# A change to a kernel

A Trainium2 kernel in Tile. Each change is traced through the code before it is run; then its result is given, and at the end why.

## The inputs

From the reference program:

~~~python
kernel_name = 'mk_gnn_resnorm_d1_gnn_r16_0762b3'
~~~

The reference program's inputs, by name, type and shape:

~~~text
x: float32 [512, 768]
src: int32 [16896]
dst: int32 [16896]
L0_gnn_W1: float32 [768, 6144]
L0_gnn_a_src1: float32 [8, 768]
L0_gnn_a_dst1: float32 [8, 768]
L0_gnn_b1: float32 [6144]
L0_gnn_W2: float32 [6144, 768]
L0_gnn_a_src2: float32 [1, 768]
L0_gnn_a_dst2: float32 [1, 768]
L0_gnn_b2: float32 [768]
~~~

## The kernel

This version passes the check below.

~~~python
from contextlib import ExitStack
import concourse.bass as bass
import concourse.tile as tile
from concourse import mybir
from concourse._compat import with_exitstack
from concourse.masks import make_identity
F32 = mybir.dt.float32
F16 = mybir.dt.float16
BF16 = mybir.dt.bfloat16
I32 = mybir.dt.int32
U16 = mybir.dt.uint16
AF = mybir.ActivationFunctionType
ALU = mybir.AluOpType
AX = mybir.AxisListType
NEG_SLOPE = 0.2
EPS_DEN = 1e-16
EPS_LN = 1e-5
NO_EDGE = -1e30
def kernel_body(tc: tile.TileContext, *args):
    with ExitStack() as ctx:
        flags = ctx.enter_context(tc.tile_pool(name="flags", bufs=1))
        ctx.enter_context(tc.manual_schedule())
        flag = flags.tile([1, 1], I32, name="flag")
        again = gat_pass(tc, flag, *args)
        with tc.If(again != 0):
            gat_pass(tc, None, *args)
@with_exitstack
def gat_pass(
    ctx: ExitStack,
    tc: tile.TileContext,
    flag,
    x: bass.AP,
    src: bass.AP,
    dst: bass.AP,
    w1: bass.AP,
    a_src1: bass.AP,
    a_dst1: bass.AP,
    b1: bass.AP,
    w2: bass.AP,
    a_src2: bass.AP,
    a_dst2: bass.AP,
    b2: bass.AP,
    out: bass.AP,
):
    nc = tc.nc
    P = 128
    N, D = x.shape
    H = a_src1.shape[0]
    E = src.shape[0]
    NT = N // P
    DC = D // P
    HALF = D // 2
    EC = E // P
    EH = EC // 2
    HK = DC // 2
    HN = N // 2
    L, R = slice(0, HALF), slice(HALF, D)
    assert N == NT * P and NT == 4 and D == DC * P and E == EC * P and EC == 2 * EH and EH <= P
    assert N <= 512 and HALF <= 512 and DC == 2 * HK
    const = ctx.enter_context(tc.tile_pool(name="const", bufs=1))
    keep = ctx.enter_context(tc.tile_pool(name="keep", bufs=1))
    wpool = ctx.enter_context(tc.tile_pool(name="weights", bufs=1))
    hpool = ctx.enter_context(tc.tile_pool(name="hpool", bufs=2))
    small = ctx.enter_context(tc.tile_pool(name="small", bufs=4))
    qpool = ctx.enter_context(tc.tile_pool(name="qpool", bufs=4))
    counting = ExitStack()
    ohp = counting.enter_context(tc.tile_pool(name="onehot", bufs=1))
    mm = ctx.enter_context(tc.tile_pool(name="mm", bufs=5, space=bass.MemoryType.PSUM))
    tr = ctx.enter_context(tc.tile_pool(name="tr", bufs=2, space=bass.MemoryType.PSUM))
    bc = ctx.enter_context(tc.tile_pool(name="bc", bufs=1, space=bass.MemoryType.PSUM))
    def row_bcast(ap_row):
        return bass.AP(tensor=ap_row.tensor, offset=ap_row.offset, ap=[[0, P], [1, D]])
    idx_i = ohp.tile([EH, 2, 2, P], I32, name="idx_i")
    for j, v in enumerate((dst, src)):
        nc.sync.dma_start(idx_i[:, j], v.rearrange("(r c p) -> c r p", p=P, c=EH))
    def load_x():
        t_ = hpool.tile([P, NT, D], F32, name="hs")
        for t in range(NT):
            nc.sync.dma_start(t_[:, t, :], x[t * P:(t + 1) * P, :])
        return t_
    W1, W2, A = {}, {}, {}
    def load_w(W, h, slot, m):
        t1 = wpool.tile([P, HK, HALF], F32, name=f"{slot}t1")
        upper = m[:HK * P, :].rearrange("(k p) d -> p k d", p=P)
        nc.sync.dma_start(t1, upper[:, :, L])
        nc.gpsimd.dma_start(t1, upper[:, :, R], accum_op=ALU.add)
        W[h] = []
        for r in range(2):
            w = wpool.tile([P, HK, D], F32, name=f"{slot}{r}")
            for k in range(r * HK, (r + 1) * HK):
                nc.sync.dma_start(w[:, k - r * HK, :], m[k * P:(k + 1) * P, :])
            W[h].append(w)
        W[h].append(t1)
        def rest():
            nc.gpsimd.dma_start(W[h][0][:, :, R], m[HK * P:, R].rearrange("(k p) d -> p k d", p=P),
                                accum_op=ALU.add)
        return rest
    def load_w1(h, slot="w2"):
        return load_w(W1, h, slot, w1[:, h * D:(h + 1) * D])
    def load_w2(h, slot="w1"):
        return load_w(W2, h, slot, w2[h * D:(h + 1) * D, :])
    def load_a(h, a_s, a_d):
        A[h] = []
        for name, a in (("a_s", a_s), ("a_d", a_d)):
            v = wpool.tile([P, D], F32, name=name)
            nc.sync.dma_start(v, row_bcast(a))
            A[h].append(v)
    x_sb = hpool.tile([P, NT, D], F32, name="hs")
    W1[0] = [wpool.tile([P, HK, D], F32, name=f"w1{r}") for r in range(2)]
    nc.scalar.dma_start(x_sb[:, 2, :], x[2 * P:3 * P, :])
    for cols, tiles in ((L, (3,)), (R, (0, 1))):
        for r in range(2):
            nc.sync.dma_start(W1[0][r][:, :, cols],
                              w1[r * HK * P:(r + 1) * HK * P, cols].rearrange("(k p) d -> p k d", p=P))
        for t in tiles:
            nc.sync.dma_start(x_sb[:, t, :], x[t * P:(t + 1) * P, :])
    b1_rows = ohp.tile([H * DC, P], F32, name="b1_rows")
    nc.sync.dma_start(b1_rows, b1.rearrange("(j p) -> j p", p=P))
    load_a(0, a_src1[0], a_dst1[0])
    zeros = ohp.tile([P, 512], BF16, name="zeros")
    nc.vector.memset(zeros, 0.0)
    idle = bc.tile([P, 512], F32, name="bc")
    def keep_warm(n):
        for _ in range(n):
            nc.tensor.matmul(idle, zeros[:, :P], zeros, start=True, stop=True)
    keep_warm(9)
    nodes = ohp.tile([P, N], F16, name="nodes")
    nc.gpsimd.iota(nodes, pattern=[[1, N]], base=0, channel_multiplier=0,
                   allow_small_or_imprecise_dtypes=True)
    ident = const.tile([P, P], F32, name="ident")
    make_identity(nc, ident)
    eps_ln = const.tile([P, 1], F32, name="eps_ln")
    nc.vector.memset(eps_ln, EPS_LN)
    ones = const.tile([P, 1], F32, name="ones")
    nc.vector.memset(ones, 1.0)
    picks = const.tile([P, 2], F32, name="picks")
    for j in range(2):
        nc.vector.tensor_reduce(picks[:, j:j + 1], ident.rearrange("p (j k) -> p k j", k=32)[:, j, :], axis=AX.X,
                                op=ALU.add)
    far = const.tile([P, 1], F32, name="far")
    nc.vector.memset(far, -NO_EDGE)
    xT = keep.tile([P, DC, N], F32, name="xT")
    def turn_x(t):
        for ks in (range(4), range(4, DC)):
            ps = mm.tile([P, 512], F32, name="mm")
            for j, k in enumerate(ks):
                nc.tensor.transpose(ps[:, j * P:(j + 1) * P], x_sb[:, t, k * P:(k + 1) * P], ident)
            nc.scalar.copy(xT[:, ks.start:ks.stop, t * P:(t + 1) * P],
                           ps[:, :len(ks) * P].rearrange("p (k n) -> p k n", n=P))
    general = flag is None
    idx_f = ohp.tile([EH, 2, 2, P], F32, name="idx_f")
    if general:
        nc.vector.tensor_copy(idx_f, idx_i)
        idx = ohp.tile([P, 2, EC], F32, name="idx")
        psi = tr.tile([P, 512], F32, name="tr")
        for j in range(2):
            for r in range(2):
                nc.tensor.transpose(psi[:, (2 * j + r) * EH:(2 * j + r + 1) * EH], idx_f[:, j, r, :],
                                    ident[:EH, :EH])
        nc.vector.tensor_copy(idx, psi[:, :2 * EC].rearrange("p (j c) -> p j c", j=2))
    else:
        B, SLACK = 32, 10
        blocks = []
        for c in range(EC):
            m = (c + 0.5) * P * N / E
            b = int(m // B)
            lo, hi = b - (m - b * B < SLACK), b + ((b + 1) * B - m < SLACK)
            blocks.append(range(max(lo, 0), min(hi, N // B - 1) + 1))
        at = [0]
        for b in blocks:
            at.append(at[-1] + len(b))
        NB = at[EC]
        assert NB + EC <= 512 and max(map(len, blocks)) <= 2
        pick = ohp.tile([EH, NB], F32, name="pick")
        base = ohp.tile([P, NB], F32, name="base")
        lo = 0
        while lo < EC:
            hi, k = lo + 1, len(blocks[lo])
            while hi % EH and blocks[hi] == blocks[lo]:
                hi += 1
            copy = nc.vector.tensor_copy if lo < 5 * EC // 8 else nc.scalar.copy
            copy(pick[:, at[lo]:at[hi]].rearrange("p (c k) -> p c k", k=k),
                 ident[:EH, lo % EH:(hi - 1) % EH + 1].unsqueeze(2).to_broadcast([EH, hi - lo, k]))
            for j, b in enumerate(blocks[lo]):
                nc.gpsimd.memset(base[:, at[lo]:at[hi]].rearrange("p (c k) -> p c k", k=k)[:, :, j], float(b * B))
            lo = hi
        nc.vector.tensor_copy(idx_f, idx_i)
        turn_x(2)
        psi = tr.tile([P, 512], F32, name="tr")
        for r in range(2):
            cols = slice(at[r * EH], at[(r + 1) * EH])
            nc.tensor.matmul(psi[:, cols], idx_f[:, 0, r, :], pick[:, cols], start=True, stop=True)
        for r in range(2):
            nc.tensor.transpose(psi[:, NB + r * EH:NB + (r + 1) * EH], idx_f[:, 1, r, :], ident[:EH, :EH])
        rel = ohp.tile([P, NB], F16, name="rel")
        nc.vector.tensor_tensor(rel, psi[:, :NB], base, op=ALU.subtract)
        idx = ohp.tile([P, EC], F32, name="idx")
        nc.vector.tensor_copy(idx, psi[:, NB:NB + EC])
    cnt = keep.tile([P, NT, N], F32, name="cnt")
    absent = keep.tile([P, NT, N], BF16, name="absent")
    xS = keep.tile([P, 3, HK, HN], F32, name="xS")
    scr = keep.tile([P, D], BF16, name="scr")
    V = keep.tile([P, DC, 2], F32, name="V")
    al2 = keep.tile([P, 2, NT], F32, name="al2")
    own2 = keep.tile([P, NT], F32, name="own2")
    def left(aT, s):
        a11, a12 = aT[:, :HK, :HN], aT[:, HK:, :HN]
        a21, a22 = aT[:, :HK, HN:], aT[:, HK:, HN:]
        tt = nc.vector.tensor_tensor
        return dict(P1=a11, P2=a12, P3=s[:, 2], P4=a22, P5=s[:, 0], P6=s[:, 1], P7=a21), [
            lambda: tt(s[:, 0], a21, a22, op=ALU.subtract),
            lambda: tt(s[:, 1], s[:, 0], a11, op=ALU.subtract),
            lambda: tt(a21, a11, a21, op=ALU.subtract),
            lambda: tt(s[:, 2], a12, s[:, 1], op=ALU.add),
        ]
    def right(W_, slot):
        lo, hi, t1 = W_
        b11, t3, b21, b22 = lo[:, :, L], lo[:, :, R], hi[:, :, L], hi[:, :, R]
        t2, t4 = (wpool.tile([P, HK, HALF], F32, name=f"{slot}t{j}") for j in (2, 4))
        tt = nc.vector.tensor_tensor
        return dict(P1=b11, P2=b21, P3=b22, P4=t4, P5=t1, P6=t2, P7=t3), [
            lambda: tt(t2, t1, b22, op=ALU.add),
            lambda: tt(t4, t2, b21, op=ALU.add),
        ]
    def product(ps, A_, B_, p, i, start, between=None):
        for k in range(HK):
            if between and k == HK - 1:
                between()
            nc.tensor.matmul(ps[:, :HALF], A_[p][:, k, i * P:(i + 1) * P], B_[p][:, k, :],
                             start=start and k == 0, stop=k == HK - 1, skip_group_check=True)
    HS, AL, BC = {}, {}, {}
    def new_alpha(h):
        AL[h] = (small.tile([P, NT], F32, name="al_s"), small.tile([P, NT], F32, name="al_d"))
    def half_logits(h, t):
        return [lambda al=al, a=a, sign=sign: nc.vector.scalar_tensor_tensor(
            scr, HS[h][:, t, :], sign, a, op0=ALU.mult, op1=ALU.mult, accum_out=al[:, t:t + 1])
            for al, a, sign in zip(AL[h], A[h], (1.0, -1.0))]
    def logits(h, feats, t):
        for al, a, sign in zip(AL[h], A[h], (1.0, -1.0)):
            nc.vector.scalar_tensor_tensor(scr, feats[:, t, :], sign, a, op0=ALU.mult,
                                           op1=ALU.mult, accum_out=al[:, t:t + 1])
    def projection(h, XA, B_):
        HS[h] = hs = hpool.tile([P, NT, D], F32, name="hs")
        new_alpha(h)
        bank = {}
        tt = nc.vector.tensor_tensor
        def pair(p, i, start, empty):
            def multiply():
                if start:
                    bank[i] = mm.tile([P, 512], F32, name="mm")
                product(bank[i], XA, B_, p, i, start)
            return multiply, lambda: empty(i, bank[i][:, :HALF])
        steps = [
            ("P1", True, lambda i, ps: nc.scalar.copy(hs[:, 2 + i, L], ps)),
            ("P2", False, lambda i, ps: nc.scalar.copy(hs[:, i, L], ps)),
            ("P6", True, lambda i, ps: tt(hs[:, i, R], hs[:, 2 + i, L], ps, op=ALU.add)),
            ("P7", True, lambda i, ps: tt(hs[:, 2 + i, R], hs[:, i, R], ps, op=ALU.add)),
            ("P4", False, lambda i, ps: tt(hs[:, 2 + i, L], hs[:, i, R], ps, op=ALU.add)),
            ("P5", True, lambda i, ps: tt(hs[:, 2 + i, R], ps, hs[:, 2 + i, R], op=ALU.subtract)),
            ("P3", False, lambda i, ps: tt(hs[:, i, R], ps, hs[:, i, R], op=ALU.subtract)),
        ]
        return [pair(p, i, start, empty) for p, start, empty in steps for i in range(2)]
    def second(h, A_, B_):
        bank = {}
        def pair(p, i, start, acc, new):
            def multiply(between=None):
                if start:
                    bank[i] = mm.tile([P, 512], F32, name="mm")
                product(bank[i], A_, B_, p, i, start, between)
            def empty():
                a, ps = acc(i), bank[i][:, :HALF]
                if new and (h == 0 or h == H - 1 and p == "P1"):
                    nc.vector.tensor_scalar(a, ps, -1.0 if p == "P7" else 1.0, None, op0=ALU.mult)
                else:
                    nc.vector.tensor_tensor(a, a, ps, op=ALU.subtract if p == "P7" else ALU.add)
            return multiply, empty
        steps = [
            ("P1", True, lambda i: u2[:, i, :], True),
            ("P2", False, lambda i: h2[:, i, L], True),
            ("P6", True, lambda i: u2[:, i, :], False),
            ("P7", True, lambda i: h2[:, 2 + i, R], True),
            ("P4", False, lambda i: h2[:, 2 + i, L], True),
            ("P5", True, lambda i: h2[:, 2 + i, R], False),
            ("P3", False, lambda i: h2[:, i, R], True),
        ]
        return [pair(p, i, *rest) for p, *rest in steps for i in range(2)]
    load_w1(1, "w2")()
    sums1 = {name: wpool.tile([P, HK, HALF], F32, name=f"w2t{j}") for name, j in (("P6", 2), ("P4", 4))}
    for n, (r, cols) in enumerate(((0, L), (0, R), (1, R), (1, L))):
        part = w1[r * HK * P:(r + 1) * HK * P, D:2 * D][:, cols].rearrange("(k p) d -> p k d", p=P)
        for name in ("P6", "P4") if n < 3 else ("P4",):
            if n:
                nc.gpsimd.dma_start(sums1[name], part, accum_op=ALU.add)
            else:
                nc.sync.dma_start(sums1[name], part)
    b1T = const.tile([P, H * DC], F32, name="b1T")
    nb1T = const.tile([P, H * DC], F32, name="nb1T")
    def counted(t, ps):
        nc.scalar.copy(cnt[:, t, :], ps[:, :N])
        nc.scalar.activation(absent[:, t, :], ps[:, :N], AF.Relu, bias=far, scale=NO_EDGE)
    def whole_projection(h):
        HS[h] = hs = hpool.tile([P, NT, D], F32, name="hs")
        new_alpha(h)
        bank = {}
        def step(t, cols, r):
            def multiply():
                if r == 0:
                    bank[t, cols.start] = mm.tile([P, 512], F32, name="mm")
                ps = bank[t, cols.start][:, :HALF]
                for k in range(HK):
                    nc.tensor.matmul(ps, xT[:, r * HK + k, t * P:(t + 1) * P], W1[h][r][:, k, cols],
                                     start=r == 0 and k == 0, stop=r == 1 and k == HK - 1)
                if r == 1:
                    nc.scalar.copy(hs[:, t, cols], ps)
            return multiply
        groups = ((2, L), (3, L), (2, R), (3, R), (0, L), (0, R), (1, L), (1, R))
        return [step(t, cols, r) for t, cols in groups for r in range(2)]
    def spread(h):
        pool, name = (bc, "bc") if h else (tr, "tr")
        BC[h] = pool.tile([P, 512], F32, name=name)
        for t in range(NT):
            nc.tensor.transpose(BC[h][:, t * P:(t + 1) * P],
                                AL[h][0][:, t:t + 1].to_broadcast([P, P]), ident)
    def lift(h, t):
        q = qpool.tile([P, N], F32, name="q")
        nc.scalar.activation(q, BC[h][:, :N], AF.Identity, bias=AL[h][1][:, t:t + 1], scale=-1.0)
        return q
    def leak(q):
        nc.vector.scalar_tensor_tensor(q, q, NEG_SLOPE, q, op0=ALU.mult, op1=ALU.min)
    def rank(q, t):
        nmax = small.tile([P, 1], F32, name="nmax")
        nc.vector.tensor_tensor_reduce(out=q, in0=q, in1=absent[:, t, :], scale=1.0, scalar=-NO_EDGE,
                                       op0=ALU.add, op1=ALU.min, accum_out=nmax)
        nc.scalar.activation(q, q, AF.Exp, bias=nmax, scale=-1.0)
        return q
    def turn_b1():
        psb = mm.tile([P, 512], F32, name="mm")
        nc.tensor.transpose(psb[:, :H * DC], b1_rows, ident[:H * DC, :H * DC])
        nc.scalar.copy(b1T, psb[:, :H * DC])
        nc.scalar.activation(nb1T, psb[:, :H * DC], AF.Copy, scale=-1.0)
    XA, xsums = left(xT, xS)
    lo_, hi_, t1_ = W1[1]
    B1 = dict(P1=lo_[:, :, L], P2=hi_[:, :, L], P3=hi_[:, :, R], P5=t1_, P7=lo_[:, :, R], **sums1)
    items = whole_projection(0)
    again = None
    if not general:
        order = []
        for g in range(NT):
            rs = [[c for c in range(EC) if int((c + 0.5) * P * N / E) // B == b] for b in range(g * 4, g * 4 + 4)]
            while any(rs):
                order.append([r.pop(0) for r in rs if r])
        hits = {}
        for b in (b for bs in blocks for b in bs):
            hits[b] = hits.get(b, 0) + 1
        todo = dict(hits)
        cps, done = {}, 0
        od = ohp.tile([P, NB, B], BF16, name="odw", bufs=1)
        def destinations(lo, hi):
            lo, hi = at[lo], at[hi]
            nc.vector.tensor_tensor(od[:, lo:hi, :],
                                    rel[:, lo:hi].unsqueeze(2).to_broadcast([P, hi - lo, B]),
                                    nodes[:, :B].unsqueeze(1).to_broadcast([P, hi - lo, B]),
                                    op=ALU.is_equal)
        def inside():
            below = ohp.tile([P, NB], F16, name="below")
            nc.vector.tensor_scalar(below, rel, float(B), None, op0=ALU.is_lt)
            nc.vector.scalar_tensor_tensor(below, rel, 0.0, below, op0=ALU.is_ge, op1=ALU.mult, accum_out=found)
        def sources(wave):
            hot = {}
            for c in wave:
                hot[c] = ohp.tile([P, N], BF16, name="os", bufs=32)
                nc.vector.tensor_scalar(hot[c], nodes, idx[:, c:c + 1], None, op0=ALU.is_equal)
            return hot
        queues = [[] for _ in range(0, P, B)]
        def count(batch, hot, rest):
            nonlocal done
            for c, b in ((c, b) for wave in batch for c in wave for b in blocks[c]):
                queues[b * B % P // B].append((c, b, hot[c]))
            while any(queues) and (rest or all(queues) or sum(map(len, queues)) > 3):
                for c, b, h_ in [q_.pop(0) for q_ in queues if q_]:
                    t, r = b * B // P, b * B % P
                    if t not in cps:
                        pool, name = (bc, "bc") if t == 2 else (tr, "tr")
                        cps[t] = pool.tile([P, 512], F32, name=name)
                    nc.tensor.matmul(cps[t][r:r + B, :N], od[:, at[c] + b - blocks[c][0], :], h_,
                                     start=todo[b] == hits[b], stop=todo[b] == 1,
                                     tile_position=(0, r), skip_group_check=True)
                    todo[b] -= 1
            while done < NT and all(todo[b] == 0 for b in range(done * P // B, (done + 1) * P // B)):
                counted(done, cps[done])
                done += 1
        turns = {1: 3, 5: 0, 9: 1}
        keep_warm(1)
        found = const.tile([P, 1], F32, name="found")
        pst = bc.tile([P, 512], F32, name="bc")
        wholes = len(items)
        extra = {0: [inside], 2: xsums[:1], 4: [lambda: logits(0, HS[0], 2)],
                 5: [xsums[1], lambda: logits(0, HS[0], 3)], 6: [*xsums[2:], lambda: logits(0, HS[0], 0)],
                 7: [lambda: logits(0, HS[0], 1)]}
        BW = 4
        batches = [order[i:i + BW] for i in range(0, len(order), BW)]
        pos, ready, quarter = 0, 0, EC // NT
        for n, batch in enumerate(batches):
            while ready <= max(c for wave in batch for c in wave):
                destinations(ready, ready + quarter)
                ready += quarter
            if n == 3:
                nc.vector.tensor_scalar(flag, pst[:1, :1], -1.0, float(E), op0=ALU.mult, op1=ALU.add)
            hot = {c: o for wave in batch for c, o in sources(wave).items()}
            for f in extra.pop(n, []):
                f()
            want = min(((n + 1) * (wholes + 4) * BW + len(order) - 1) // len(order), wholes + 4)
            while pos < want:
                if pos == wholes:
                    pairs = projection(1, XA, B1)
                    items += [lambda p=p: (p[0](), p[1]()) for p in pairs[:4]]
                if pos in turns:
                    turn_x(turns[pos])
                items[pos]()
                pos += 1
            if n == 2:
                turn_b1()
            if n + 1 == len(batches):
                spread(0)
                q = [lift(0, t) for t in range(NT)]
                for t in range(NT - 1):
                    leak(q[t])
                for t in range(NT - 1):
                    rank(q[t], t)
            if n == 1:
                nc.tensor.matmul(pst[:1, :1], found, ones, start=True, stop=True)
            if n == 4:
                again = nc.values_load(flag[:1, :1], min_val=0, max_val=E)
            count(batch, hot, n + 1 == len(batches))
        assert not extra and pos == len(items) and done == NT
    else:
        for t in range(NT):
            ps = mm.tile([P, 512], F32, name="mm")
            for c in range(EC):
                o1 = ohp.tile([P, P], BF16, name="od", bufs=4)
                o2 = ohp.tile([P, N], BF16, name="os", bufs=32)
                nc.vector.tensor_scalar(o1, nodes[:, t * P:(t + 1) * P], idx[:, 0, c:c + 1], None,
                                        op0=ALU.is_equal)
                nc.vector.tensor_scalar(o2, nodes, idx[:, 1, c:c + 1], None, op0=ALU.is_equal)
                nc.tensor.matmul(ps[:, :N], o1, o2, start=c == 0, stop=c == EC - 1)
            counted(t, ps)
            turn_x(t)
        turn_b1()
        for f in items + xsums:
            f()
        for t in range(NT):
            logits(0, HS[0], t)
        pairs = projection(1, XA, B1)
        for m, e in pairs[:4]:
            m()
            e()
        spread(0)
        q = [lift(0, t) for t in range(NT)]
        for t in range(NT - 1):
            leak(q[t])
        for t in range(NT - 1):
            rank(q[t], t)
    counting.close()
    late = ctx.enter_context(tc.tile_pool(name="late", bufs=1))
    h2 = late.tile([P, NT, D], F32, name="h2")
    u2 = late.tile([P, 2, HALF], F32, name="u2")
    gT = late.tile([P, DC, N], F32, name="gT")
    gS = late.tile([P, 3, HK, HN], F32, name="gS")
    PT = late.tile([P, NT, N], F32, name="PT")
    pS = late.tile([P, 3, 2, HN], F32, name="pS")
    work = ctx.enter_context(tc.tile_pool(name="work", bufs=2))
    def weigh(q, t, scale=True):
        den = small.tile([P, 1], F32, name="den")
        nc.vector.scalar_tensor_tensor(q, q, 1.0, cnt[:, t, :], op0=ALU.mult, op1=ALU.mult,
                                       accum_out=den)
        rden = small.tile([P, 1], F32, name="rden")
        nc.vector.tensor_scalar(rden, den, EPS_DEN, None, op0=ALU.add)
        nc.vector.reciprocal(rden, rden)
        if scale:
            nc.vector.tensor_scalar(q, q, rden, None, op0=ALU.mult)
        return rden
    def turn(q, t):
        ps = tr.tile([P, 512], F32, name="tr")
        for s in range(NT):
            nc.tensor.transpose(ps[:, s * P:(s + 1) * P], q[:, s * P:(s + 1) * P], ident)
        nc.scalar.copy(PT[:, :, t * P:(t + 1) * P], ps[:, :N].rearrange("p (s d) -> p s d", d=P))
    parted = {}
    def turn_out(q, t):
        apart = work.tile([P, N], F32, name="nr").bitcast(U16)
        nc.scalar.copy(apart.rearrange("p (h n) -> p h n", h=2), q.bitcast(U16).rearrange("p (n h) -> p h n", h=2))
        parted[t] = work.tile([P, N], F32, name="zr", bufs=3).bitcast(U16)
        nc.sync.dma_start(parted[t].rearrange("p (j d) -> p j d", d=P), apart, transpose=True)
    def turn_in(t):
        nc.scalar.copy(PT.rearrange("p s n -> p (s n)").bitcast(U16).rearrange("p (s n h) -> p s n h", s=NT, h=2)[
            :, :, t * P:(t + 1) * P, :], parted.pop(t).rearrange("p (h s d) -> p s d h", h=2, s=NT))
    def elu(h, c, z, cols, name, spare=None):
        j = h * DC + c
        n = z.shape[-1]
        neg = work.tile([P, n], F32, name=f"n{name}")
        pos = work.tile([P, n], F32, name=f"z{name}", bufs=3 if name == "r" else 2) if spare is None else spare
        nc.scalar.activation(neg, z, AF.Relu, bias=nb1T[:, j:j + 1], scale=-1.0)
        nc.scalar.activation(pos, z, AF.Relu, bias=b1T[:, j:j + 1])
        nc.scalar.activation(neg, neg, AF.Exp, scale=-1.0)
        return lambda: nc.vector.scalar_tensor_tensor(gT[:, c, cols], neg, -1.0, pos, op0=ALU.add, op1=ALU.add)
    def aggregate(h, c):
        ps = mm.tile([P, 512], F32, name="mm")
        for s in range(NT):
            nc.tensor.matmul(ps[:, :N], HS[h][:, s, c * P:(c + 1) * P], PT[:, s, :],
                             start=(s == 0), stop=(s == NT - 1))
        return elu(h, c, ps[:, :N], slice(0, N), "r")
    near, far_ = slice(0, HN), slice(HN, N)
    def left_sums(h):
        hs = HS[h]
        a11, a12, a21, a22 = hs[:, :2, L], hs[:, 2:, L], hs[:, :2, R], hs[:, 2:, R]
        s1, s2, s4 = (gS.rearrange("p a k n -> p a (k n)")[:, j, :].rearrange("p (k n) -> p k n", k=2)
                      for j in range(3))
        tt = nc.vector.tensor_tensor
        return dict(P1=a11, P2=a12, P3=s4, P4=a22, P5=s1, P6=s2, P7=a21), [
            lambda: tt(s1, a21, a22, op=ALU.subtract),
            lambda: tt(s2, s1, a11, op=ALU.subtract),
            lambda: tt(a21, a11, a21, op=ALU.subtract),
            lambda: tt(s4, a12, s2, op=ALU.add),
        ]
    def right_sums():
        b11, b12, b21, b22 = PT[:, :2, near], PT[:, :2, far_], PT[:, 2:, near], PT[:, 2:, far_]
        t1, t2, t4 = pS[:, 0], pS[:, 1], pS[:, 2]
        tt = nc.vector.tensor_tensor
        return dict(P1=b11, P2=b21, P3=b22, P4=t4, P5=t1, P6=t2, P7=b12), [
            lambda: tt(t1, b11, b12, op=ALU.add),
            lambda: tt(t2, t1, b22, op=ALU.add),
            lambda: tt(b12, b12, b22, op=ALU.add),
            lambda: tt(t4, t2, b21, op=ALU.add),
        ]
    def mixed(h, A_, B_, fill):
        tt = nc.vector.tensor_tensor
        behind = []
        def some(n):
            for f in fill[:n]:
                f()
            del fill[:n]
        for c in range(HK):
            u = work.tile([P, HN], F32, name="u")
            w = work.tile([P, HN], F32, name="w")
            zr = work.tile([P, N], F32, name="zr", bufs=3)
            bank = {}
            def part(p, over=None):
                if over is None:
                    bank[p] = mm.tile([P, 512], F32, name="mm")
                else:
                    bank[p] = bank[over]
                for k in range(2):
                    nc.tensor.matmul(bank[p][:, :HN], A_[p][:, k, c * P:(c + 1) * P], B_[p][:, k, :],
                                     start=over is None and k == 0, stop=k == 1, skip_group_check=True)
                return bank[p][:, :HN]
            nc.scalar.copy(u, part("P1"))
            if behind:
                behind = behind[0]()
            tt(u, u, part("P6"), op=ALU.add)
            tt(w, u, part("P7"), op=ALU.add)
            for f in behind[:1]:
                f()
            near_l = elu(h, c, part("P2", over="P1"), near, "l")
            some(1)
            tt(zr[:, far_], part("P5"), w, op=ALU.subtract)
            for f in behind[1:]:
                f()
            tt(zr[:, near], u, part("P4", over="P7"), op=ALU.add)
            near_l()
            tt(u, part("P3", over="P5"), u, op=ALU.subtract)
            some(-(-len(fill) // (2 * (HK - c) - 1)))
            def others(c=c, u=u, zr=zr):
                return [elu(h, HK + c, zr, slice(0, N), "r", spare=zr), elu(h, c, u, far_, "l", spare=u)]
            behind = [others]
        return behind[0]()
    load_a(1, a_src1[1], a_dst1[1])
    AA, lsums = left_sums(0)
    BB, rsums = right_sums()
    some_logits = half_logits(1, 2)
    def give(t):
        weigh(q[t], t)
        turn_out(q[t], t)
    done = {n: (lambda n=n: pairs[n][1]()) for n in range(4, 13)}
    beside = {4: [lambda: give(0)], 5: [done[4]], 6: [done[5]], 7: [done[6], lambda: give(1)],
              8: [done[7], lambda: leak(q[3]), lambda: rank(q[3], 3), lambda: turn_in(0)], 9: [lambda: give(2), done[8]],
              10: [lambda: give(3), lambda: turn_in(1), done[9]], 11: [done[10], lsums[0]],
              12: [done[11], lambda: turn_in(2), *lsums[1:3]], 13: [done[12], lambda: turn_in(3), *rsums[:2]]}
    for n in range(4, 14):
        pairs[n][0]()
        for f in beside[n]:
            f()
        if n == 10:
            load_w2(0)()
            B2, pending = right(W2[0], "w1")
    pairs[13][1]()
    for f in rsums[2:]:
        f()
    besides = [lsums[3], *some_logits]
    for h in range(H - 1):
        if h + 2 < H:
            load_w1(h + 2)()
        else:
            A[H] = []
            for j, a in ((2, a_src2[0]), (4, a_dst2[0])):
                v = wpool.tile([P, HK, HALF], F32, name=f"w2t{j}").rearrange("p k n -> p (k n)")[:, :D]
                nc.sync.dma_start(v, row_bcast(a))
                A[H].append(v)
            last_sum = load_w2(H - 1, "w2")
        GA, gsums = left(gT, gS)
        if h + 2 < H:
            finish = mixed(h, AA, BB, besides + [p for t in ((0, 1) if h else (0, 1, 3)) for p in half_logits(h + 1, t)])
        else:
            finish = []
            for c in range(DC):
                finish.append(aggregate(h, c))
                if c:
                    finish.pop(0)()
                if c < 2:
                    logits(h + 1, HS[h + 1], c)
                else:
                    for k in ((0, 1), (2,), (3,), (4, 5))[c - 2]:
                        for v, a, sign in zip(range(2), A[H], (1.0, -1.0)):
                            nc.vector.scalar_tensor_tensor(scr, W2[H - 1][k // HK][:, k % HK, :], sign, a,
                                                           op0=ALU.mult, op1=ALU.mult, accum_out=V[:, k, v:v + 1])
        besides = []
        if h + 2 < H:
            load_a(h + 2, a_src1[h + 2], a_dst1[h + 2])
        pairs = second(h, GA, B2)
        for m, _ in pairs[:2]:
            m()
        pairs[0][1]()
        for f in finish:
            f()
        gsums[0]()
        pairs[1][1]()
        gsums[1]()
        if pending:
            pending.pop(0)()
        spread(h + 1)
        pairs[2][0]()
        gsums[2]()
        pairs[3][0]()
        gsums[3]()
        if pending:
            pending.pop(0)()
        pairs[2][1]()
        pairs[3][1]()
        last = h + 2 == H
        q = [lift(h + 1, 0)]
        for n in range(2, 7):
            (m0, e0), (m1, e1) = pairs[2 * n:2 * n + 2]
            m0()
            if not last:
                m1()
            if n < 6:
                leak(q[n - 2])
                rank(q[n - 2], n - 2)
            if n < 5:
                q.append(lift(h + 1, n - 1))
            if last:
                if n > 3:
                    turn(q[n - 4], n - 4)
                if n == 6:
                    weigh(q[3], 3)
                m1(lambda: turn(q[3], 3) if n == 6 else None)
            if not last and n == 6:
                turn_in(0)
                weigh(q[2], 2)
                turn_out(q[2], 2)
            e0()
            if last and 2 < n < 6:
                weigh(q[n - 3], n - 3)
            if not last and 3 < n < 6:
                weigh(q[n - 4], n - 4)
                turn_out(q[n - 4], n - 4)
            if not last and n == 6:
                weigh(q[3], 3)
                turn_out(q[3], 3)
                load_w2(h + 1)()
            e1()
        if h + 2 < H:
            B_, sums = right(W1[h + 2], "w2")
            pairs = projection(h + 2, XA, B_)
            for n in range(14):
                pairs[n][0]()
                if n == 0:
                    turn_in(1)
                    B2, sums2 = right(W2[h + 1], "w1")
                if n in (1, 3):
                    sums[n // 2]()
                if n == 1:
                    AA, sums3 = left_sums(h + 1) if h + 3 < H else (None, [])
                pairs[n][1]()
                if n in (2, 4):
                    turn_in(1 + n // 2)
                if n == 5 and h + 3 < H:
                    BB, sums3 = right_sums()
                if 1 <= n < 9 and h + 3 < H:
                    sums3.pop(0)()
                if n in (9, 10):
                    sums2.pop(0)()
                if n in (11, 13):
                    logits(h + 2, HS[h + 2], 2 + (n - 11) // 2)
        else:
            last_sum()
            B2, sums2 = right(W2[H - 1], "w1")
    xr = load_x()
    b2_bc = wpool.tile([P, HK, D], F32, name="w10")[:, 0, :]
    nc.sync.dma_start(b2_bc, row_bcast(b2))
    AL[H] = (al2[:, 0, :], al2[:, 1, :])
    GA, gsums = left(gT, gS)
    finish = []
    parts = [(h2[:, 2 + i, L], i, ALU.add) for i in range(2)] + [
        (h2[:, j + i, R], i, ALU.subtract) for j in (2, 0) for i in range(2)]
    def fold(parts):
        for part, i, op in parts:
            nc.vector.tensor_tensor(part, part, u2[:, i, :], op=op)
    for c in range(DC):
        finish.append(aggregate(H - 1, c))
        if c:
            finish.pop(0)()
        if c == 0:
            fold(parts)
        elif c < 5:
            logits(H, h2, c - 1)
        if c in (2, 4):
            sums2.pop(0)()
    rows = tr.tile([P, 512], F32, name="tr")
    nc.vector.memset(rows, 0.0)
    def add_rows(lhsT, rhs, j, cols, start, stop):
        nc.tensor.matmul(rows[32 * j:32 * j + 2, cols], lhsT, rhs, start=start, stop=stop,
                         tile_position=(0, 32 * j), skip_group_check=True)
    every = slice(0, N)
    pairs = second(H - 1, GA, B2)
    pairs[0][0]()
    for c in range(4):
        add_rows(V[:, c, :], gT[:, c, :], c, every, True, c == 3)
    pairs[1][0]()
    pairs[0][1]()
    finish.pop(0)()
    for c in (4, 5):
        add_rows(V[:, c, :], gT[:, c, :], c - 4, every, False, True)
    for t in range(NT):
        add_rows(al2[:, :, t], ident, 2, slice(t * P, (t + 1) * P), False, t == NT - 1)
    row2 = work.tile([P, N], F32, name="nr")
    nc.scalar.copy(row2, rows[:, :N])
    gsums[0]()
    gsums[1]()
    pairs[1][1]()
    pairs[2][0]()
    BC[H] = bc.tile([P, 512], F32, name="bc")
    nc.tensor.matmul(BC[H][:, :N], picks[:, 0:1].to_broadcast([P, P]), row2, start=True, stop=True)
    own = tr.tile([P, 512], F32, name="tr")
    for t in range(NT):
        nc.tensor.matmul(own[:, t:t + 1], row2[:, t * P:(t + 1) * P], picks[:, 1:2], start=True, stop=True)
    gsums[2]()
    pairs[3][0]()
    gsums[3]()
    nc.vector.tensor_copy(own2, own[:, :NT])
    AL[H] = (None, own2)
    pairs[2][1]()
    pairs[3][1]()
    q, rden = [lift(H, 0)], []
    for n in range(2, 7):
        (m0, e0), (m1, e1) = pairs[2 * n:2 * n + 2]
        m0()
        m1()
        if n < 6:
            leak(q[n - 2])
            rank(q[n - 2], n - 2)
        if n < 5:
            q.append(lift(H, n - 1))
        if n < 6:
            e0()
        if n > 2:
            rden.append(weigh(q[n - 3], n - 3, scale=False))
            if n > 4:
                turn_in(n - 5)
            turn_out(q[n - 3], n - 3)
        if n == 6:
            fold(parts[2:4])
            e0()
        e1()
        if n == 2:
            fold(parts[:2])
    fold(parts[4:])
    def bias(t):
        nc.vector.tensor_tensor(xr[:, t, :], xr[:, t, :], b2_bc, op=ALU.add)
    bias(0)
    y = hpool.tile([P, NT, D], F32, name="hs")
    for t in range(NT):
        edges = (0, HALF, D) if t + 1 < NT else (0, HALF, HALF + 2 * P, D)
        parts = [slice(a, b) for a, b in zip(edges, edges[1:])]
        st = small.tile([P, len(parts), nc.vector.BN_STATS_DIM], F32, name=f"st{len(parts)}")
        for g, cols in enumerate(parts):
            ps = mm.tile([P, 512], F32, name="mm")
            for s in (2, 3, 0, 1):
                nc.tensor.matmul(ps[:, :cols.stop - cols.start], PT[:, s, t * P:(t + 1) * P], h2[:, s, cols],
                                 start=(s == 2), stop=(s == 1))
            if t < 2 and g == 0:
                turn_in(2 + t)
            nc.vector.scalar_tensor_tensor(y[:, t, cols], ps[:, :cols.stop - cols.start], rden[t], xr[:, t, cols],
                                           op0=ALU.mult, op1=ALU.add)
            nc.vector.bn_stats(st[:, g, :], y[:, t, cols])
            if g == 0 and t + 1 < NT:
                bias(t + 1)
        mv = small.tile([P, nc.vector.BN_AGGR_DIM], F32, name="mv")
        nc.vector.bn_aggr(mv, st)
        rstd = small.tile([P, 1], F32, name="rstd")
        nc.scalar.activation(rstd, mv[:, 1:2], AF.Sqrt, bias=eps_ln)
        nc.vector.reciprocal(rstd, rstd)
        halves = ((slice(0, D), nc.sync),) if t + 1 < NT else ((L, nc.sync), (R, nc.scalar))
        for cols, queue in halves:
            nc.vector.tensor_scalar(y[:, t, cols], y[:, t, cols], mv[:, 0:1], rstd, op0=ALU.subtract, op1=ALU.mult)
            queue.dma_start(out[t * P:(t + 1) * P, cols], y[:, t, cols])
    return again
_INS = ['x', 'src', 'dst', 'L0_gnn_W1', 'L0_gnn_a_src1', 'L0_gnn_a_dst1', 'L0_gnn_b1',
        'L0_gnn_W2', 'L0_gnn_a_src2', 'L0_gnn_a_dst2', 'L0_gnn_b2']
_OUTS = [((512, 768), 'float32')]
def kernel(**inputs):
    import numpy as _np
    import concourse.bacc as _bacc
    import concourse.tile as _tile
    from concourse import mybir as _mybir
    from concourse.bass_utils import run_bass_kernel_spmd as _run
    nc = _bacc.Bacc("TRN2", target_bir_lowering=False, num_devices=1)
    arrays, args = {}, []
    for name in _INS:
        a = _np.ascontiguousarray(inputs[name])
        arrays[f"in_{name}_dram"] = a
        args.append(nc.dram_tensor(f"in_{name}_dram", a.shape, _mybir.dt.from_np(a.dtype), kind="ExternalInput").ap())
    for i, (shape, dtype) in enumerate(_OUTS):
        dt = _mybir.dt.from_np(_np.dtype(dtype))
        args.append(nc.dram_tensor(f"out_{i}_dram", shape, dt, kind="ExternalOutput").ap())
    with _tile.TileContext(nc) as tc:
        kernel_body(tc, *args)
    r = _run(nc, [arrays], core_ids=[0])
    got = tuple(r.results[0][f"out_{i}_dram"] for i in range(len(_OUTS)))
    return got[0]
~~~

## The check

Each version is built for the chip and then run in the instruction-level simulator with its race detector on. The run must end, and the outputs must be finite and agree with the reference within bounds. A version can fail by a data race, a semaphore race, a deadlock, NaN or inf, wrong values, a read of memory that it has not written, or a refusal by the build. The simulator fills memory that was never written with NaN and refuses most reads of bytes that still belong to an earlier tile. Tile gives a tile its slot at its first write; tiles of one tag take their slots in the order in which the code first writes them, while other ready work may be reordered; a deadlock over slots is found when the kernel is built. The race detector takes semaphore waits and drains, with what follows from them, as order. Queue order serves between TensorE's matmuls and transposes, except in the row-tile case below; on another engine it does not order a compute instruction's write after an earlier compute instruction's read, whatever the distance. It also counts as data races, when nothing orders them, two engines on one PSUM bank and 32-partition quadrant, reads included; two matmuls from different row tiles of one tiling mode into one bank and quadrant; and two Pool instructions in which different Q7 cores both read or both write the same 16 partitions, the cores being counted from each operand's start partition. A wait on an engine's compute instruction covers its earlier compute instructions. Most reads of SBUF or PSUM bytes last written under another tensor's name are refused, padding included.

## Change 1, to the kernel above

~~~diff
--- before.py
+++ after.py
@@ -65,9 +65,10 @@
     qpool = ctx.enter_context(tc.tile_pool(name="qpool", bufs=4))
     counting = ExitStack()
     ohp = counting.enter_context(tc.tile_pool(name="onehot", bufs=1))
-    mm = ctx.enter_context(tc.tile_pool(name="mm", bufs=5, space=bass.MemoryType.PSUM))
     tr = ctx.enter_context(tc.tile_pool(name="tr", bufs=2, space=bass.MemoryType.PSUM))
     bc = ctx.enter_context(tc.tile_pool(name="bc", bufs=1, space=bass.MemoryType.PSUM))
+    mm = counting.enter_context(tc.tile_pool(name="mm0", bufs=3, space=bass.MemoryType.PSUM))
+    held = counting.enter_context(tc.tile_pool(name="held", bufs=2, space=bass.MemoryType.PSUM))
     def row_bcast(ap_row):
         return bass.AP(tensor=ap_row.tensor, offset=ap_row.offset, ap=[[0, P], [1, D]])
     idx_i = ohp.tile([EH, 2, 2, P], I32, name="idx_i")
@@ -107,15 +108,31 @@
             A[h].append(v)
     x_sb = hpool.tile([P, NT, D], F32, name="hs")
     W1[0] = [wpool.tile([P, HK, D], F32, name=f"w1{r}") for r in range(2)]
-    nc.scalar.dma_start(x_sb[:, 2, :], x[2 * P:3 * P, :])
-    for cols, tiles in ((L, (3,)), (R, (0, 1))):
-        for r in range(2):
-            nc.sync.dma_start(W1[0][r][:, :, cols],
-                              w1[r * HK * P:(r + 1) * HK * P, cols].rearrange("(k p) d -> p k d", p=P))
-        for t in tiles:
-            nc.sync.dma_start(x_sb[:, t, :], x[t * P:(t + 1) * P, :])
+    def block(m, r, cols):
+        return m[r * HK * P:(r + 1) * HK * P, cols].rearrange("(k p) d -> p k d", p=P)
+    w1_0 = w1[:, :D]
+    for r, cols in enumerate((L, R)):
+        nc.scalar.dma_start(x_sb[:, :2, cols], x[:2 * P, cols].rearrange("(t p) d -> p t d", p=P))
+        nc.sync.dma_start(W1[0][r][:, :, L], block(w1_0, r, L))
+    for t in (2, 3):
+        nc.sync.dma_start(x_sb[:, t, :], x[t * P:(t + 1) * P, :])
     b1_rows = ohp.tile([H * DC, P], F32, name="b1_rows")
     nc.sync.dma_start(b1_rows, b1.rearrange("(j p) -> j p", p=P))
+    W1[0].append(wpool.tile([P, HK, HALF], F32, name="w1t1"))
+    nc.sync.dma_start(W1[0][2], block(w1_0, 0, L))
+    for r in (1, 0):
+        nc.sync.dma_start(W1[0][r][:, :, R], block(w1_0, r, R))
+    def sums_by_dma(W_, m, slot):
+        lo_, hi_, t1_ = W_
+        t2, t4 = (wpool.tile([P, HK, HALF], F32, name=f"{slot}t{j}") for j in (2, 4))
+        for t_, cols in ((t2, R), (t4, L)):
+            nc.sync.dma_start(t_, block(m, 1, cols))
+        def additions():
+            nc.gpsimd.dma_start(t2, t1_, accum_op=ALU.add)
+            nc.gpsimd.dma_start(t4, t2, accum_op=ALU.add)
+        return dict(P1=lo_[:, :, L], P2=hi_[:, :, L], P3=hi_[:, :, R], P4=t4, P5=t1_, P6=t2,
+                    P7=lo_[:, :, R]), additions
+    B0, additions0 = sums_by_dma(W1[0], w1_0, "w1")
     load_a(0, a_src1[0], a_dst1[0])
     zeros = ohp.tile([P, 512], BF16, name="zeros")
     nc.vector.memset(zeros, 0.0)
@@ -140,13 +157,12 @@
     far = const.tile([P, 1], F32, name="far")
     nc.vector.memset(far, -NO_EDGE)
     xT = keep.tile([P, DC, N], F32, name="xT")
-    def turn_x(t):
-        for ks in (range(4), range(4, DC)):
-            ps = mm.tile([P, 512], F32, name="mm")
-            for j, k in enumerate(ks):
-                nc.tensor.transpose(ps[:, j * P:(j + 1) * P], x_sb[:, t, k * P:(k + 1) * P], ident)
-            nc.scalar.copy(xT[:, ks.start:ks.stop, t * P:(t + 1) * P],
-                           ps[:, :len(ks) * P].rearrange("p (k n) -> p k n", n=P))
+    def turn_x(t, r):
+        ps = mm.tile([P, 512], F32, name="mm")
+        for k in range(HK):
+            nc.tensor.transpose(ps[:, k * P:(k + 1) * P], x_sb[:, t, (r * HK + k) * P:(r * HK + k + 1) * P], ident)
+        nc.scalar.copy(xT[:, r * HK:(r + 1) * HK, t * P:(t + 1) * P],
+                       ps[:, :HALF].rearrange("p (k n) -> p k n", n=P))
     general = flag is None
     idx_f = ohp.tile([EH, 2, 2, P], F32, name="idx_f")
     if general:
@@ -185,7 +201,8 @@
                 nc.gpsimd.memset(base[:, at[lo]:at[hi]].rearrange("p (c k) -> p c k", k=k)[:, :, j], float(b * B))
             lo = hi
         nc.vector.tensor_copy(idx_f, idx_i)
-        turn_x(2)
+        turn_x(0, 0)
+        turn_x(1, 0)
         psi = tr.tile([P, 512], F32, name="tr")
         for r in range(2):
             cols = slice(at[r * EH], at[(r + 1) * EH])
@@ -284,37 +301,45 @@
             ("P3", False, lambda i: h2[:, i, R], True),
         ]
         return [pair(p, i, *rest) for p, *rest in steps for i in range(2)]
+    nc.gpsimd.dma_start(W1[0][2], block(w1_0, 0, R), accum_op=ALU.add)
+    nc.gpsimd.dma_start(W1[0][0][:, :, R], block(w1_0, 1, R), accum_op=ALU.add)
+    additions0()
     load_w1(1, "w2")()
-    sums1 = {name: wpool.tile([P, HK, HALF], F32, name=f"w2t{j}") for name, j in (("P6", 2), ("P4", 4))}
-    for n, (r, cols) in enumerate(((0, L), (0, R), (1, R), (1, L))):
-        part = w1[r * HK * P:(r + 1) * HK * P, D:2 * D][:, cols].rearrange("(k p) d -> p k d", p=P)
-        for name in ("P6", "P4") if n < 3 else ("P4",):
-            if n:
-                nc.gpsimd.dma_start(sums1[name], part, accum_op=ALU.add)
-            else:
-                nc.sync.dma_start(sums1[name], part)
+    B1, additions1 = sums_by_dma(W1[1], w1[:, D:2 * D], "w2")
+    additions1()
     b1T = const.tile([P, H * DC], F32, name="b1T")
     nb1T = const.tile([P, H * DC], F32, name="nb1T")
     def counted(t, ps):
         nc.scalar.copy(cnt[:, t, :], ps[:, :N])
         nc.scalar.activation(absent[:, t, :], ps[:, :N], AF.Relu, bias=far, scale=NO_EDGE)
-    def whole_projection(h):
+    def first_projection(h, XA, B_):
         HS[h] = hs = hpool.tile([P, NT, D], F32, name="hs")
         new_alpha(h)
         bank = {}
-        def step(t, cols, r):
+        def step(p, over, i, out, op):
             def multiply():
-                if r == 0:
-                    bank[t, cols.start] = mm.tile([P, 512], F32, name="mm")
-                ps = bank[t, cols.start][:, :HALF]
-                for k in range(HK):
-                    nc.tensor.matmul(ps, xT[:, r * HK + k, t * P:(t + 1) * P], W1[h][r][:, k, cols],
-                                     start=r == 0 and k == 0, stop=r == 1 and k == HK - 1)
-                if r == 1:
-                    nc.scalar.copy(hs[:, t, cols], ps)
-            return multiply
-        groups = ((2, L), (3, L), (2, R), (3, R), (0, L), (0, R), (1, L), (1, R))
-        return [step(t, cols, r) for t, cols in groups for r in range(2)]
+                if over is None:
+                    bank[p, i] = (held if p == "P1" else mm).tile([P, 512], F32, name="held" if p == "P1" else "mm")
+                else:
+                    bank[p, i] = bank[over, i]
+                product(bank[p, i], XA, B_, p, i, over is None)
+            def empty():
+                ps, o = bank[p, i][:, :HALF], out(i)
+                if op is None:
+                    nc.scalar.copy(o, ps)
+                else:
+                    nc.vector.tensor_tensor(o, o, ps, op=op)
+            return multiply, empty, op is not None
+        steps = [
+            ("P1", None, lambda i: hs[:, i, L], None),
+            ("P2", None, lambda i: hs[:, i, L], ALU.add),
+            ("P5", None, lambda i: hs[:, 2 + i, R], None),
+            ("P3", "P5", lambda i: hs[:, i, R], None),
+            ("P6", "P1", lambda i: hs[:, i, R], ALU.subtract),
+            ("P7", "P1", lambda i: hs[:, 2 + i, R], ALU.subtract),
+            ("P4", "P1", lambda i: hs[:, 2 + i, L], None),
+        ]
+        return [step(p, over, i, out, op) for p, over, out, op in steps for i in range(2)]
     def spread(h):
         pool, name = (bc, "bc") if h else (tr, "tr")
         BC[h] = pool.tile([P, 512], F32, name=name)
@@ -339,9 +364,7 @@
         nc.scalar.copy(b1T, psb[:, :H * DC])
         nc.scalar.activation(nb1T, psb[:, :H * DC], AF.Copy, scale=-1.0)
     XA, xsums = left(xT, xS)
-    lo_, hi_, t1_ = W1[1]
-    B1 = dict(P1=lo_[:, :, L], P2=hi_[:, :, L], P3=hi_[:, :, R], P5=t1_, P7=lo_[:, :, R], **sums1)
-    items = whole_projection(0)
+    items = first_projection(0, XA, B0)
     again = None
     if not general:
         order = []
@@ -365,9 +388,21 @@
             below = ohp.tile([P, NB], F16, name="below")
             nc.vector.tensor_scalar(below, rel, float(B), None, op0=ALU.is_lt)
             nc.vector.scalar_tensor_tensor(below, rel, 0.0, below, op0=ALU.is_ge, op1=ALU.mult, accum_out=found)
-        def sources(wave):
+        nidx = ohp.tile([P, EC], F32, name="nidx")
+        nc.scalar.activation(nidx, idx, AF.Copy, scale=-1.0)
+        def sources(chunks, with_scalar, between):
             hot = {}
-            for c in wave:
+            shared = chunks[3::4] if with_scalar else []
+            own = [c for c in chunks if c not in shared]
+            for c in shared:
+                hot[c] = ohp.tile([P, N], BF16, name="os", bufs=32)
+                off = ohp.tile([P, N], F16, name="off", bufs=2)
+                nc.scalar.activation(off, nodes, AF.Abs, bias=nidx[:, c:c + 1])
+                nc.scalar.activation(hot[c], off, AF.Relu, bias=ones, scale=-1.0)
+            for j, c in enumerate(own):
+                if j == len(own) // 2:
+                    for f in between:
+                        f()
                 hot[c] = ohp.tile([P, N], BF16, name="os", bufs=32)
                 nc.vector.tensor_scalar(hot[c], nodes, idx[:, c:c + 1], None, op0=ALU.is_equal)
             return hot
@@ -389,35 +424,42 @@
             while done < NT and all(todo[b] == 0 for b in range(done * P // B, (done + 1) * P // B)):
                 counted(done, cps[done])
                 done += 1
-        turns = {1: 3, 5: 0, 9: 1}
+        turns = {1: [(0, 1), (1, 1)], 3: [(2, 0), (3, 0), (2, 1), (3, 1)]}
         keep_warm(1)
         found = const.tile([P, 1], F32, name="found")
         pst = bc.tile([P, 512], F32, name="bc")
         wholes = len(items)
-        extra = {0: [inside], 2: xsums[:1], 4: [lambda: logits(0, HS[0], 2)],
-                 5: [xsums[1], lambda: logits(0, HS[0], 3)], 6: [*xsums[2:], lambda: logits(0, HS[0], 0)],
-                 7: [lambda: logits(0, HS[0], 1)]}
+        s1, s2, s3, s4 = xsums
+        extra = {0: [inside], 1: [s1, s2, s4], 3: [s3], 5: [lambda: logits(0, HS[0], 0)],
+                 6: [lambda: logits(0, HS[0], 1), lambda: logits(0, HS[0], 2)], 7: [lambda: logits(0, HS[0], 3)]}
+        wants = [3, 4, 7, 10, 12, 14, 16, 18]
         BW = 4
         batches = [order[i:i + BW] for i in range(0, len(order), BW)]
-        pos, ready, quarter = 0, 0, EC // NT
+        pos, ready, quarter, waiting = 0, 0, EC // NT, []
         for n, batch in enumerate(batches):
-            while ready <= max(c for wave in batch for c in wave):
+            chunks = [c for wave in batch for c in wave]
+            while ready <= max(chunks):
                 destinations(ready, ready + quarter)
                 ready += quarter
             if n == 3:
                 nc.vector.tensor_scalar(flag, pst[:1, :1], -1.0, float(E), op0=ALU.mult, op1=ALU.add)
-            hot = {c: o for wave in batch for c, o in sources(wave).items()}
+            hot = sources(chunks, n > 1, waiting)
+            waiting = []
             for f in extra.pop(n, []):
                 f()
-            want = min(((n + 1) * (wholes + 4) * BW + len(order) - 1) // len(order), wholes + 4)
-            while pos < want:
+            while n < len(wants) and pos < wants[n]:
                 if pos == wholes:
                     pairs = projection(1, XA, B1)
-                    items += [lambda p=p: (p[0](), p[1]()) for p in pairs[:4]]
-                if pos in turns:
-                    turn_x(turns[pos])
-                items[pos]()
+                    items += [(m, e, False) for m, e in pairs[:4]]
+                multiply, empty, on_vector = items[pos]
+                multiply()
+                if on_vector:
+                    waiting.append(empty)
+                else:
+                    empty()
                 pos += 1
+                for t, r in turns.get(pos, []):
+                    turn_x(t, r)
             if n == 2:
                 turn_b1()
             if n + 1 == len(batches):
@@ -432,7 +474,7 @@
             if n == 4:
                 again = nc.values_load(flag[:1, :1], min_val=0, max_val=E)
             count(batch, hot, n + 1 == len(batches))
-        assert not extra and pos == len(items) and done == NT
+        assert not extra and not waiting and pos == len(items) and done == NT
     else:
         for t in range(NT):
             ps = mm.tile([P, 512], F32, name="mm")
@@ -444,10 +486,14 @@
                 nc.vector.tensor_scalar(o2, nodes, idx[:, 1, c:c + 1], None, op0=ALU.is_equal)
                 nc.tensor.matmul(ps[:, :N], o1, o2, start=c == 0, stop=c == EC - 1)
             counted(t, ps)
-            turn_x(t)
+            for r in range(2):
+                turn_x(t, r)
         turn_b1()
-        for f in items + xsums:
+        for f in xsums:
             f()
+        for m, e, _ in items:
+            m()
+            e()
         for t in range(NT):
             logits(0, HS[0], t)
         pairs = projection(1, XA, B1)
@@ -461,6 +507,7 @@
         for t in range(NT - 1):
             rank(q[t], t)
     counting.close()
+    mm = ctx.enter_context(tc.tile_pool(name="mm", bufs=5, space=bass.MemoryType.PSUM))
     late = ctx.enter_context(tc.tile_pool(name="late", bufs=1))
     h2 = late.tile([P, NT, D], F32, name="h2")
     u2 = late.tile([P, 2, HALF], F32, name="u2")
~~~

### Trace

**Step 1. Hunks.**
- Pools: PSUM `mm` (5 bufs) becomes `mm0` (3) plus `held` (2) on `counting`.
- Loads: x tiles 0 and 1 come by column halves; head 0's weights gain `w1t1`, `w1t2`, `w1t4`.
- `turn_x(t, r)`: three transposes, one bank, one copy.
- Accumulating DMAs: head 0 added, head 1 rewritten as SBUF to SBUF sums.
- `first_projection` replaces `whole_projection`.
- `sources` gains ScalarE one-hots (`nidx`, `off`) and deferred empties.
- Batch loop: new `turns`, `extra`, `wants`, `waiting`.
- General path: adapted calls.
- After `counting.close()`: `mm` reopened with 5 bufs.

**Step 2. PSUM space.** tr 2 + bc 1 + mm0 3 + held 2 = 8 banks. Closing `counting` frees the last two pools, then 2 + 1 + 5 = 8. The functions using `mm` read the enclosing variable when called, so they see the new pool. Does a pair straddle the swap? `pairs[:4]` are P1 and P2, both run before the close; P2 takes its bank from P1. `pairs[4]` onward begin at P6 with `start` True and a new tile. No bank is carried over.

**Step 3. SBUF.** The asserts and D = 768 give HK = 3, HALF = 384, HN = 256. `ohp` grows by `nidx` (EC floats) and two `off` tiles of 1024 bytes, a few KiB. `late` and `work` take that room later. Late is 12288 + 3072 + 12288 + 9216 + 8192 + 6144 = 51200 bytes; work adds roughly 18 KiB. `ohp` with EC = 132 is about 57 KiB, so the later peak still governs. The `w1t1/t2/t4` tags already occur in `load_w2` and `right(..., "w1")` with equal shapes.

**Step 4. Weight sums.** Are the four sums right? t1 starts as `block(w1_0, 0, L)` = b11, then adds `block(w1_0, 0, R)`, giving b11+b12. `W1[0][0][:, :, R]` += b22 gives t3 = b12+b22. t2 starts as b22 and adds t1; t4 starts as b21 and adds t2. Those match `right`: t2 = t1+b22, t4 = t2+b21. The t1 accumulation is written before `additions0()`, so Tile sees t1's write, then t2's read; t2's write, then t4's read. The Trainium skill says that accumulating DMAs on one queue are not ordered and need the semaphore; these dependencies are on tracked tiles, so Tile emits the waits. Accumulation is issued from GpSimd, as required, and without cast. For head 1, `load_w1(1, "w2")()` completes t1 and t3 in the code before `additions1()`.

**Step 5. Algebra.** XA gives s1 = a21−a22, s2 = s1−a11, P7's left = a11−a21, s4 = a12+s2. The old projection yields C11 = P1+P2, C12 = P5+P3−P1−P6, C21 = P1+P6+P7+P4, C22 = P5−P1−P6−P7. New steps: `hs[i,L]` = P1, then += P2. `hs[2+i,R]` = P5. P3 runs over P5's bank, so `hs[i,R]` = P5+P3. P6 over P1: `hs[i,R]` −= P1+P6. P7 over that: `hs[2+i,R]` −= P1+P6+P7. P4 over that is copied to `hs[2+i,L]`. All four agree. Is accumulation kept? `product(..., over is None)` sets `start` only for a new bank, and no other start lands in that bank while its tile is live; the written bits stay set.

**Step 6. Batches, first trips.** The old `extra` ran to key 7 with `assert not extra`, so there are at least 8 batches; EC = 132 gives 9, the first two of 16 chunks. Before the loop, `turn_x(0,0)`, `turn_x(1,0)` fill a11.
n=0, want 3: item 0 (P1, i=0) reads a11. pos 1 triggers (0,1),(1,1), filling a12. Item 1; item 2 (P2, i=0) reads a12. pos 3 triggers the other four transposes. P2's bank waits for VectorE.
Does mm0 run dry? P2 i=0 holds one of three; each turn tile is freed by its immediate ScalarE copy, so two remain to rotate.
n=1: `sources` runs the empty after 8 of 16 chunks; os slots 17 to 32 are unused, so nothing there waits on TensorE. Then s1, s2, s4 read complete xT. Item 3 is deferred.

**Step 7. Middle trips.**
n=2: item 3's empty, then P5 i=0, P5 i=1, P3 i=0. P5 banks take two slots, `turn_b1` the third: exactly three live.
n=3: s3 overwrites a21 after s1 read it; P3 i=1, then P6 twice, deferred.
n=4: P6's empties precede P7 in code, so the held bank is read before P7 adds. P7 reads the overwritten a21, as intended.
n=5: P7's empties, then P4.

**Step 8. Last trips and logits.** n=5 logits tile 0: L from P2, R from P6's empty at n=4. n=6 logits 1 and 2: tile 2 has P7's empty and P4 from n=5. n=7 logits 3, before `spread(0)`. Items 14 to 17 run at n=6 and 7; HS[1] takes x_sb's slot after all transposes. wants[7] = 18 meets `pos == len(items)`, and `waiting` is empty because the added entries carry False.

**Step 9. ScalarE one-hots.** `off` = |node − idx|: integers below 512 are exact in F16. Relu(1−off) is 1 or 0 exactly. `ones`, `nidx` are fp32 [P,1] biases written earlier. Abs is one of the filler functions in every table set by the Trainium skill.
Could os slots deadlock? Batch n needs slots of batch n−2 or earlier. `count` leaves at most three entries, and in the next call each nonempty queue pops its oldest first, so batch n−2 is consumed by count(n−1), which stands earlier in code. `off` has two buffers with its reader on the same engine; Tile tracks that reuse.

**Step 10. Bank races.** P3's TensorE write after ScalarE's copy of P5, and P6/P7/P4 after ScalarE or VectorE reads of `held`, are same-tile conflicts that Tile orders. No bank is shared between two live tiles. `pst` is read at n=3 before `cps[2]` in code, unchanged.

**Step 11. General path.** It runs all xsums, then items in order with each empty at once; P5's two banks plus one fit mm0. `turn_x` covers both r for every t before xsums.

**Step 12. Forecast.** Nothing followed to a failure. The riskiest new access is TensorE's accumulation into `held` after VectorE reads it; the line `hot = sources(chunks, n > 1, waiting)` places those empties before the next products. A smaller doubt is the SBUF to SBUF accumulating DMA, whose order rests on tracked tiles. The version is expected to pass.

Verdict before the run: it passes the check (chance of passing: 83 in 100).

### Result

The version passed the check. It also gave the right result on a Trainium2 chip.

## Why change 1 passed

A near version read memory that it had not written, or went out of bounds:

~~~text
RuntimeError: Attempt to read data for sbuf tensor xT_148 (id: 24) accessed memory that's uninitialized
~~~

From that version to this one:

~~~diff
--- before.py
+++ after.py
@@ -452,6 +452,4 @@
                     pairs = projection(1, XA, B1)
                     items += [(m, e, False) for m, e in pairs[:4]]
-                for t, r in turns.get(pos, []):
-                    turn_x(t, r)
                 multiply, empty, on_vector = items[pos]
                 multiply()
@@ -461,4 +459,6 @@
                     empty()
                 pos += 1
+                for t, r in turns.get(pos, []):
+                    turn_x(t, r)
             if n == 2:
                 turn_b1()
~~~

The weak point is the order between filling `xT` and forming the left sums. `left` reads `a21` and `a22`, which are `xT[:, :HK, HN:]` and `xT[:, HK:, HN:]`: the columns of x tiles 2 and 3. `extra` runs `[s1, s2, s4]` at n=1, and this comes before that batch's item loop. The four turns under key 3 must therefore be written in batch n=0.

`wants[0]` is 3, so the loop ends when `pos` reaches 3. Here `turns.get(pos, [])` stands after `pos += 1`. It sees 3 right after the third item, still in n=0, and all of `xT` is written before s1.

In the near version the lookup stood before `multiply, empty, on_vector = items[pos]`. There `pos` 3 was first looked up in n=1, after `extra` had run. s1, `tt(s[:, 0], a21, a22, op=ALU.subtract)`, then read columns that nothing had written. The message names `xT_148` as uninitialized but not the reading instruction; s1 is the likely one, being first in code. Tile cannot wait for a write that comes later in the code. The deciding rule, no read before a write, comes from the check and its message; the order comes from the code.

The trace in hindsight. Step 6 decided it: "pos 3 triggers the other four transposes" within n=0, then "s1, s2, s4 read complete xT". That is exactly the order that the near version broke. Step 12 ranks the `held` accumulation as riskiest and does not return to this placement, though step 6 had closed it.

Recounted: 8 PSUM banks before and after the close, 51200 bytes for `late`, three live `mm0` banks at n=2, and 18 items.

Steps 3, 6 and 9 rest on EC = 132, from the 16896 entries of `src`. It gives 36 waves in 9 batches. The pass settles step 12's doubt about the SBUF to SBUF accumulating DMAs for this run, and the chip run gave the right result. Whether these runs entered the general path of step 11 is not shown.

To carry over. When a batch loop fires side work by a position counter, run the counter by hand and check whether the lookup before or after the increment lands in the batch that precedes the first reader of what it writes.
